# A change to a kernel

A Trainium2 kernel in raw Bass. Each change is traced through the code before it is run; then its result is given, and at the end why.

## The inputs

From the reference program:

~~~python
kernel_name = 'mk_prb_d1_jaxref_r8_0b5f7f'
~~~

The reference program's inputs, by name, type and shape:

~~~text
L0_attn_x: float32 [16, 256, 128]
L0_attn_Wqkv: float32 [128, 384]
L0_attn_bqkv: float32 [384]
L0_attn_Wout: float32 [128, 128]
L0_attn_bout: float32 [128]
L0_attn_omega: float32 [2, 16, 8, 32]
L0_attn_quad_nodes: float32 [2]
L0_attn_quad_weights: float32 [2]
L0_ffn_gamma_x: float32 [128]
L0_ffn_gamma_slot: float32 [128]
L0_ffn_slot_embeds: float32 [8, 64, 128]
L0_ffn_w1: float32 [128, 512]
L0_ffn_w2: float32 [512, 128]
~~~

## The kernel

This version passes the check below. Parts that the changes do not touch are left out, as marked.

~~~python
from contextlib import ExitStack
import concourse.bass as bass
from concourse import mybir
F32 = mybir.dt.float32
F32R = mybir.dt.float32r
F16 = mybir.dt.float16
BF16 = mybir.dt.bfloat16
ALU = mybir.AluOpType
ACT = mybir.ActivationFunctionType
AX_X = mybir.AxisListType.X
B, T, C = 16, 256, 128
HEADS, HD = 16, 8
R, M = 2, 32
GROUPS = HEADS // 4
QUADS = 4
TILES = T // 128
SLOTS = 512
NCH = SLOTS // 128
HID = 512
MCH = HID // 128
LN_EPS = 1e-5
NORM_FLOOR = 1e-24
VAR_FLOOR = NORM_FLOOR * LN_EPS / C
# ... lines 24 to 37 left out
def after(eng, sem, value):
    if isinstance(value, int) and value <= 0:
        return
    eng.wait_ge(sem, value)
def hold(eng, sem, value):
    if isinstance(value, int) and value <= 0:
        return
    eng.wait_ge(sem, value)
    eng.nop(nofuse=True)
def v_col(a):
    return (HD + 1) * (a % 2)
# ... lines 49 to 55 left out
def run_rows(eng, row):
    for u in range(2):
        row((0, u), u == 0, True, True)
    with eng.Fori(1, B // 2 - 1) as i:
        for u in range(2):
            row((i, u), False, True, True)
    for u in range(2):
        row((B // 2 - 1, u), False, u == 0, False)
def build(nc, x, Wqkv, bqkv, Wout, bout, omega, nodes, weights, gamma_x, gamma_slot, slot_embeds,
          w1, w2, out):
    with ExitStack() as ctx:
        def sb(name, shape, dt=F32):
            return ctx.enter_context(nc.sbuf_tensor(name, shape, dt))
        def pb(name, shape):
            return ctx.enter_context(nc.psum_tensor(name, shape, F32))
        def sem(name):
            return ctx.enter_context(nc.semaphore(name))
# ... lines 73 to 77 left out
        wqkv_lo = sb("wqkv_lo", [128, 384], F32R)
        w1_f = sb("w1_f", [128, HID])
        w1_hi = sb("w1_hi", [128, HID], F32R)
        w1_lo = sb("w1_lo", [128, HID], F32R)
        w2_sb = sb("w2_sb", [128, MCH, 128])
        wout_sb = sb("wout_sb", [128, 128])
        bqkv_bc = sb("bqkv_bc", [128, 384])
        bout_bc = sb("bout_bc", [128, 128])
        gx_bc = sb("gx_bc", [128, 128])
        gx_col = sb("gx_col", [128, 1])
# ... lines 88 to 98 stand in the diff
        om_scale = sb("om_scale", [128, R])
        coef = sb("coef", [128, 1])
        coef_pos = sb("coef_pos", [128, 1])
        coef_ln = sb("coef_ln", [128, 1])
        f_bias = sb("f_bias", [128, 1])
        f_low = sb("f_low", [128, 1])
        f_high = sb("f_high", [128, 1])
        omega_f = sb("omega_f", [128, GROUPS, 128])
        omega_st = sb("omega_st", [128, GROUPS, 128], F16)
        xin = sb("xin", [128, 2, TILES, C])
        xres = sb("xres", [128, 2, TILES, C])
        bn6 = sb("bn6", [128, TILES, 6])
        mv = sb("mv", [128, TILES, 2])
        small = sb("small", [128, 12, 64])
        junk = sb("junk", [128, NCH, C])
        xg = sb("xg", [128, 2, TILES, C + 1])
# ... lines 115 to 121 left out
        vw = sb("vw", [128, 2, TILES, HEADS, 32])
# ... lines 123 to 128 left out
        attn = sb("attn", [128, TILES, C])
# ... lines 130 to 133 left out
        comb_t = sb("comb_t", [128, NCH, T])
        slot_rs = sb("slot_rs", [128, 2, 2])
        slot_v = sb("slot_v", [128, NCH, 128])
        slot_hi = sb("slot_hi", [128, SLOTS], F32R)
        slot_lo = sb("slot_lo", [128, SLOTS], F32R)
        hid_t = sb("hid_t", [128, MCH, SLOTS])
        proc = sb("proc", [128, NCH, 129])
        comb_rs = sb("comb_rs", [128, TILES])
        ffn_res = sb("ffn_res", [128, 2, TILES, C])
        out_sb = sb("out_sb", [128, 2, TILES, C])
        p_s = pb("p_s", [128, 2, 512])
        p_t = pb("p_t", [128, 2, 512])
        x01 = pb("x01", [128, 2, 512])
        x23 = pb("x23", [128, 2, 512])
        d_qkv = sem("d_qkv")
# ... lines 149 to 154 stand in the diff
        d_bo = sem("d_bo")
        om_zero = sem("om_zero")
        d_x = [sem(f"d_x{u}") for u in range(2)]
        d_out = [sem(f"d_out{u}") for u in range(2)]
        pool_id = sem("pool_id")
        vz_const = sem("vz_const")
        wq_split = sem("wq_split")
        w1_split = sem("w1_split")
        gs_s = sem("gs_s")
        f_in = sem("f_in")
        f_root = sem("f_root")
        f_pos = sem("f_pos")
        f_ln = sem("f_ln")
        f_ok = sem("f_ok")
        om_s = sem("om_s")
        s_zero = sem("s_zero")
        se_ss = sem("se_ss")
        se_cl = sem("se_cl")
        se_a = sem("se_a")
        se_nw = sem("se_nw")
        se_ok = sem("se_ok")
        se_t = sem("se_t")
        se_h = sem("se_h")
# ... lines 178 to 239 left out
        fi_ok = sem("fi_ok")
        rf_ok = sem("rf_ok")
        o1_ok = sem("o1_ok")
        o2_ok = sem("o2_ok")
        VE, VL, VY, VT, SG, NQ, NM, NL, NY, NT, CS, CT_ = range(12)
        def stacked(a):
            return stack[:, :, :, :, :, a, :].rearrange("p j k g u d -> p (j k g u) d")
        def parted():
            return qk_n[:, :, :].rearrange("p j (h d) -> p (j h) d", d=16)
        def home(b, g):
# ... lines 250 to 259 stand in the diff
                                      omega[r].rearrange("(g q) d m -> q d g m", q=4)[2 * u + h]).then_inc(d_om, 16)
        def squares(eng, b):
            hold(eng, qkvs_ok, count(b, 1, 1))
            eng.tensor_tensor(qk_sq[:, :, :], qkv[:, :, 0:256], qkv[:, :, 0:256], ALU.mult).then_inc(sq_ok, 1)
        def qk_apply(eng, b):
            hold(eng, qk_nw, count(b, 3, 3))
            rn = small[:, NT, :].rearrange("p (j h a) -> p j h a", j=2, a=1).broadcast_to([128, 2, 32, HD])
            eng.tensor_tensor(qk_n[:, :, :].rearrange("p j (h d) -> p j h d", d=HD),
                              qkv[:, :, 0:256].rearrange("p j (h d) -> p j h d", d=HD), rn,
                              ALU.mult).then_inc(qkn_ok, 1)
        def stack_low(eng, b):
            hold(eng, sthi_ok, count(b, 1, 1))
            hold(eng, d_st, count(b, 16, 0))
            hold(eng, qkn_ok, count(b, 1, 1))
            eng.tensor_tensor(stacked(1), parted(), stacked(0), ALU.subtract).then_inc(stlo_ok, 1)
        block = ctx.enter_context(nc.Block())
        @block.sync
        def _(sp):
            def load_x(b, off):
                hold(sp, xg_ok, count(b, 1, -1))
                hold(sp, xr_ok, count(b, 1, -1))
                v = x[bass.ds(off, T), :].rearrange("(a p) c -> p a c", p=64)
                sp.dma_start(xin[0:64, b[1], :, :], v[:, 0:4:3, :]).then_inc(d_x[b[1]], 16)
                sp.dma_start(xin[64:128, b[1], :, :], v[:, 1:3, :]).then_inc(d_x[b[1]], 16)
            def store(b, off):
                hold(sp, o2_ok, count(b, 1, 1))
                v = out[bass.ds(off, T), :].rearrange("(a p) c -> p a c", p=64)
                sp.dma_start(v[:, 0:4:3, :], out_sb[0:64, b[1], :, :]).then_inc(d_out[b[1]], 16)
                sp.dma_start(v[:, 1:3, :], out_sb[64:128, b[1], :, :]).then_inc(d_out[b[1]], 16)
            def turn_stack(b):
                hold(sp, sthi_ok, count(b, 1, 1))
                hold(sp, stlo_ok, count(b, 1, 1))
                hold(sp, stcp_ok, count(b, 1, 1))
                hold(sp, ft_ok, count(b, 4, -4))
                hold(sp, fg_ok, count(b, 4, -4))
                sp.dma_start_transpose(stack_t[:, b[1], :, :, :, :].rearrange("p j k g t -> p (j k g) t"),
                                       stack[:, :, :, :, :, :, :].rearrange("p j k g u a d -> p (j k g u a d)")
                                       ).then_inc(d_st, 16)
            def place(b, k):
                i, u = b
                if isinstance(i, int):
                    return (2 * i + u + k) * T
                return sp.snap(i * (2 * T) + (u + k) * T)
            def spread(dst, src, n):
                return sp.dma_start(dst[:, :], src.rearrange("(a n) -> a n", a=1).broadcast_to([dst.shape[0], n]))
# ... lines 305 to 324 stand in the diff
            turn_stack((0, 0))
            def row(b, first, nxt, nxt2):
                if nxt2:
                    load_x(step(b, 2), place(b, 2))
                if not first:
                    turn_stack(b)
                if not first and not is_row(b, 1):
                    store(step(b, -2), place(b, -2))
            run_rows(sp, row)
            for u in range(2):
                store((B // 2 - 1, u), (B - 2 + u) * T)
            for u in range(2):
                sp.wait_ge(d_out[u], 16 * B)
        LATE = 2
        @block.gpsimd
        def _(pool):
            pool.memset(omega_f[:, :, :], 0.0).then_inc(om_zero, 1)
            pool.memset(stack[:, :, :, :, :, 3, :].rearrange("p j k g u d -> p (j k g u) d"), 0.0).then_inc(st_zero, 1)
            pool.memset(ident[:, :], 1.0).then_inc(pool_id, 1)
            pool.memset(causal[:, :], 1.0).then_inc(pool_id, 1)
            pool.wait_ge(pool_id, 2)
            pool.affine_select(out=ident[:, :], in_=ident[:, :], compare_op=ALU.is_equal, fill=0.0, base=0,
                               pattern=[[-1, 128]], channel_multiplier=1).then_inc(pool_id, 1)
            for o in (0, 256):
                last = pool.affine_select(out=causal[:, o:o + 128], in_=causal[:, o:o + 128], compare_op=ALU.is_ge,
                                          fill=0.0, base=0, pattern=[[1, 128]], channel_multiplier=-1)
            last.then_inc(pool_id, 1)
            pool.wait_ge(pool_id, 4)
            pool.memset(s_sb[:, 0, 0, :], 0.0).then_inc(s_zero, 1)
            pool.wait_ge(s_zero, 1)
            pool.memset(causal[0:64, 320:384], 0.0).then_inc(s_zero, 1)
            pool.memset(causal[64:128, 256:320], 1.0).then_inc(s_zero, 1)
            pool.wait_ge(s_zero, 3)
# ... lines 358 to 364 stand in the diff
                last = pool.memset(vw[:, :, :, QUADS * a:QUADS * a + QUADS, one:one + 1], 1.0)
            last.then_inc(vz_const, 1)
            pool.wait_ge(vz_const, 2)
            def residual(b):
                hold(pool, d_x[b[1]], landed(b, 1))
                hold(pool, o1_ok, count(b, 1, -1))
                pool.tensor_tensor(xres[:, b[1], :, :], xin[:, b[1], :, :],
                                   bout_bc[:, :].rearrange("p (a c) -> p a c", a=1).broadcast_to([128, TILES, C]),
                                   ALU.add).then_inc(xr_ok, 1)
            def place_v(b):
                hold(pool, qkvs_ok, count(b, 1, 1))
                hold(pool, cx_ok, count(b, 4, -4))
                for a in range(4):
                    heads = slice(QUADS * a, QUADS * a + QUADS)
                    c = 256 + 32 * a
                    last = pool.tensor_copy(vw[:, b[1], :, heads, v_col(a):v_col(a) + HD],
                                            qkv[:, :, c:c + 32].rearrange("p j (h d) -> p j h d", d=HD))
                last.then_inc(v_ok, 1)
            def mask_pair(b, p):
                hold(pool, ev_ok, count(b, 2, p - 5))
                v = s_sb[:, p, :, :].rearrange("p k (a t) -> p k a t", t=128)[:, :, 0:3:2, :]
                m = causal[:, :].rearrange("p (k a t) -> p k a t", k=1, t=128)[:, :, 0:3:2, :].broadcast_to(
                    [128, 2, 2, 128])
                pool.tensor_tensor(v, v, m, ALU.mult).then_inc(mb_ok, 1)
            def mask_b(b, p):
                hold(pool, eb_ok, count(b, 6, p + 1))
# ... lines 391 to 405 stand in the diff
                    mask_pair(bp, 6)
                    mask_pair(bp, 7)
                if nxt:
                    residual(b1)
                    squares(pool, b1)
                mask_b(b, 0)
                mask_b(b, 1)
                if nxt:
                    qk_apply(pool, b1)
                    stack_low(pool, b1)
                    place_v(b1)
# ... lines 417 to 420 left out
            run_rows(pool, row)
# ... lines 422 to 424 left out
            pool.tensor_tensor(v, v, m, ALU.mult).then_inc(mb_ok, 1)
        @block.scalar
        def _(act):
            def ln_exp(src, log, y, w, done, got):
                nc.scalar.activation(small[:, log, 0:w], small[:, src, 0:w], ACT.Ln).then_inc(done, 1)
                after(act, done, got)
                nc.scalar.activation(small[:, y, 0:w], small[:, log, 0:w], ACT.Exp, scale=-0.5).then_inc(done, 1)
# ... lines 432 to 434 left out
            def xt_high(b):
                after(act, tr_ok, count(b, 1, 1))
                src = p_t if is_row(b, 1) else x01
                nc.scalar.activation(xt_hi[:, b[1], :], src[:, 0, 0:T], ACT.Copy).then_inc(xth_ok, 1)
            def qk_root(b):
                after(act, red_ok, count(b, 2, 2))
                ln_exp(NM, NL, NY, 64, qk_a, count(b, 2, 1))
            def stack_high(b):
                after(act, qkn_ok, count(b, 1, 1))
                after(act, d_st, count(b, 16, 0))
                nc.scalar.activation(stacked(0), parted(), ACT.Copy).then_inc(sthi_ok, 1)
            def feature_exp(b, p):
                after(act, cl_ok, count(b, 8, p + 1))
                after(act, sb_ok, count(b, 8, p - 3))
                nc.scalar.activation(feat[:, p % 4, :], arg[:, p % 4, :], ACT.Exp, bias=f_bias[:, 0:1]).then_inc(fe_ok, 1)
            def evac_b(b, p):
                after(act, sb_ok, count(b, 8, p + 1))
                after(act, cx_ok, count(b, 4, p // 2 - 3))
                nc.scalar.activation(s_sb[:, p, 1, :], (p_s, p_t)[p % 2][:, 1, 0:384], ACT.Copy).then_inc(eb_ok, 1)
            def evac_pair(b, p):
# ... lines 455 to 457 left out
                nc.scalar.activation(s_sb[:, p, :, :], (p_s, p_t)[p % 2][:, :, 0:384], ACT.Copy).then_inc(ev_ok, 1)
            def ctx_copy(b, g):
                after(act, cx_ok, count(b, 4, 2 * g + 2))
                after(act, ct_ok, count(b, 1, 0))
                nc.scalar.activation(ctx_sb[:, g, :].rearrange("p (j t) -> p j t", j=TILES), home(b, g)[:, :, 384:512],
                                     ACT.Copy).then_inc(cs_ok, 1)
            def attn_copy(b):
                after(act, ab_ok, count(b, 1, 1))
                after(act, wo_ok, count(b, 1, 0))
                nc.scalar.activation(attn_t[:, :], x23[:, 1, 0:T], ACT.Copy).then_inc(as_ok, 1)
            def dispatch_exp(b):
                for j in range(TILES):
                    after(act, shd_ok, count(b, 2, j + 1))
                    nc.scalar.activation(disp[:, j, :], x01[:, j, :], ACT.Exp).then_inc(ed_ok, 1)
            def combine_exp(b):
                after(act, shc_ok, count(b, 1, 1))
                nc.scalar.activation(comb_t[:, :, :], x23[:, :, :], ACT.Exp).then_inc(ec_ok, 1)
            def slots_high(b):
                after(act, slt_ok, count(b, 1, 1))
                nc.scalar.activation(slot_hi[:, :], x01[:, 0, :], ACT.Copy).then_inc(slh_ok, 1)
            def gelu(b, half):
                after(act, hd_ok, count(b, 2, half + 1))
                nc.scalar.activation(hid_t[:, 2 * half:2 * half + 2, :], (x01, x23)[half][:, :, :],
                                     ACT.Gelu).then_inc(ge_ok, 1)
            def proc_copy(b, h):
                after(act, pr_ok, count(b, 2, h + 1))
                nc.scalar.activation(proc[:, 2 * h:2 * h + 2, 0:C],
                                     x01[:, h, 0:256].rearrange("p (c d) -> p c d", d=C), ACT.Copy).then_inc(prs_ok, 1)
            def spread(dst, src, n):
# ... lines 487 to 519 stand in the diff
                b1, b2, bp = step(b, 1), step(b, 2), step(b, -1)
                if first:
                    xt_high(b1)
                else:
                    evac_pair(bp, 6)
                    evac_pair(bp, 7)
                    ctx_copy(bp, 0)
                dispatch_exp(b)
                combine_exp(b)
                feature_exp(b, 0)
# ... lines 530 to 537 left out
                if not first:
                    ctx_copy(bp, 1)
                if nxt:
                    qk_root(b1)
# ... lines 542 to 552 left out
                if not first:
# ... lines 554 to 561 left out
            run_rows(act, row)
# ... lines 563 to 565 left out
            nc.scalar.activation(s_sb[:, 6, 1, :], p_s[:, 1, 0:384], ACT.Copy).then_inc(te_ok, 1)
# ... lines 567 to 569 left out
        def _(dve):
            def newton(src, y, t, w, done, base, extra):
                ys, ts = small[:, y, 0:w], small[:, t, 0:w]
                nc.vector.scalar_tensor_tensor(ts, ys, -0.5, ys, ALU.mult, ALU.mult).then_inc(done, 1)
                after(dve, done, count(base, 3, extra - 2))
                nc.vector.tensor_tensor(ts, ts, small[:, src, 0:w], ALU.mult).then_inc(done, 1)
                after(dve, done, count(base, 3, extra - 1))
                nc.vector.scalar_tensor_tensor(ts, ts, 1.5, ys, ALU.add, ALU.mult).then_inc(done, 1)
                after(dve, done, count(base, 3, extra))
            def ln_stats(b):
                after(dve, d_x[b[1]], landed(b, 1))
                for j in range(TILES):
                    last = nc.vector.bn_stats(bn6[:, j, :], xin[:, b[1], j, :])
                last.then_inc(ln_s, 1)
                hold(dve, ln_s, count(b, 3, 1))
                for j in range(TILES):
                    last = nc.vector.bn_aggr(mv[:, j, :], bn6[:, j, :])
                last.then_inc(ln_s, 1)
                after(dve, ln_s, count(b, 3, 2))
                nc.vector.tensor_scalar(small[:, VE, 0:2], mv[:, :, 1], LN_EPS, None, ALU.add)
                nc.vector.tensor_scalar(small[:, VE, 2:4], mv[:, :, 1], VAR_FLOOR, None, ALU.max).then_inc(ln_s, 1)
            def ln_apply(b):
# ... lines 592 to 595 left out
                for j in range(TILES):
                    last = nc.vector.tensor_scalar(xg[:, b[1], j, 0:C], xin[:, b[1], j, :], mv[:, j, 0:1],
                                                   small[:, VT, 2 + j:3 + j], ALU.subtract, ALU.mult)
                last.then_inc(xg_ok, 1)
                for j in range(TILES):
                    last = nc.vector.tensor_scalar(small[:, SG, j:j + 1], small[:, VT, j:j + 1],
                                                   small[:, VE, 2 + j:3 + j], small[:, VT, 2 + j:3 + j],
                                                   ALU.mult, ALU.mult)
                last.then_inc(sg_ok, 1)
            def xt_low(b):
                after(dve, xth_ok, count(b, 1, 1))
                src = p_t if is_row(b, 1) else x01
                nc.vector.tensor_tensor(xt_lo[:, b[1], :], src[:, 0, 0:T], xt_hi[:, b[1], :].bitcast(F32),
                                        ALU.subtract).then_inc(xtl_ok, 1)
            def qkv_bias(b):
                after(dve, sg_ok, count(b, 1, 1))
                after(dve, v_ok, count(b, 1, 0))
                after(dve, qkn_ok, count(b, 1, 0))
                for j in range(TILES):
                    after(dve, qkv_ok, count(b, 2, j + 1))
                    last = nc.vector.scalar_tensor_tensor(qkv[:, j, :], x23[:, j, 0:384], small[:, SG, j:j + 1],
                                                          bqkv_bc[:, :], ALU.mult, ALU.add)
                last.then_inc(qkvs_ok, 1)
            def qk_norms(b):
                after(dve, sq_ok, count(b, 1, 1))
                nc.vector.tensor_reduce(small[:, NQ, :], qk_sq[:, :, :].rearrange("p j (h d) -> p (j h) d", d=HD),
                                        AX_X, ALU.add).then_inc(red_ok, 1)
                after(dve, red_ok, count(b, 2, 1))
                nc.vector.tensor_scalar(small[:, NM, :], small[:, NQ, :], NORM_FLOOR, None,
                                        ALU.max).then_inc(red_ok, 1)
            def qk_newton(b):
                after(dve, qk_a, count(b, 2, 2))
                after(dve, red_ok, count(b, 2, 2))
                newton(NM, NY, NT, 64, qk_nw, b, 3)
# ... lines 630 to 636 left out
            def evac_a(b, p):
                after(dve, sa_ok, count(b, 8, p + 1))
                after(dve, cx_ok, count(b, 4, p // 2 - 3))
                nc.vector.tensor_tensor(s_sb[:, p, 0, :], (p_s, p_t)[p % 2][:, 0, 0:384], causal[:, :],
                                        ALU.mult).then_inc(ea_ok, 1)
            def ctx_norm(b):
                after(dve, ct_ok, count(b, 1, 1))
                t = x23[:, 0, :].rearrange("p (g j q r) -> p g j q r", g=2, j=TILES, q=QUADS)
                for j in range(TILES):
                    last = nc.vector.tensor_scalar(
                        den[:, j, :].rearrange("p (g k q) -> p g q k", g=2, q=QUADS),
                        t[:, :, j, :, HD:HD + 10:9], DEN_FLOOR, None, ALU.max)
                last.then_inc(dn_ok, 1)
# ... lines 650 to 653 left out
                for a in range(4):
                    rows = t[:, a // 2, :, :, v_col(a):v_col(a) + HD]
                    rn = rden[:, :, QUADS * a:QUADS * a + QUADS].rearrange("p j (q d) -> p j q d", d=1).broadcast_to(
                        [128, TILES, QUADS, HD])
                    last = nc.vector.tensor_tensor(
                        attn[:, :, 32 * a:32 * a + 32].rearrange("p j (q d) -> p j q d", d=HD), rows, rn, ALU.mult)
                last.then_inc(at_ok, 1)
            def token_maxima(b):
                after(dve, lt_ok, count(b, 2, 0))
                for j in range(TILES):
                    after(dve, lg_ok, count(b, 2, j + 1))
                    nc.vector.tensor_scalar(log_sb[:, j, :], x01[:, j, :], 1.0, LOWEST, ALU.mult, ALU.max,
                                            accum_out=maxima[:, 4 + j:5 + j]).then_inc(lc_ok, 1)
# ... lines 667 to 674 left out
            def slots_norm(b, half):
                after(dve, sl_ok, count(b, 2, half + 1))
                v = x01[:, half, 0:258].rearrange("p (c d) -> p c d", d=129)
                nc.vector.reciprocal(slot_rs[:, half, :], v[:, :, C]).then_inc(slr_ok, 1)
                after(dve, slr_ok, count(b, 2, half + 1))
                rs = slot_rs[:, half, :].rearrange("p (c d) -> p c d", d=1).broadcast_to([128, 2, C])
                nc.vector.tensor_tensor(slot_v[:, 2 * half:2 * half + 2, :], v[:, :, 0:C], rs,
                                        ALU.mult).then_inc(slv_ok, 1)
            def slots_low(b):
                after(dve, slh_ok, count(b, 1, 1))
                nc.vector.tensor_tensor(slot_lo[:, :], x01[:, 0, :], slot_hi[:, :].bitcast(F32),
                                        ALU.subtract).then_inc(sll_ok, 1)
            def add_experts(b):
                after(dve, fi_ok, count(b, 1, 1))
                v = x23[:, 0, 0:258].rearrange("p (j d) -> p j d", d=129)
                nc.vector.reciprocal(comb_rs[:, :], v[:, :, C]).then_inc(rf_ok, 1)
                after(dve, rf_ok, count(b, 1, 1))
                after(dve, xr_ok, count(b, 1, 1))
                for j in range(TILES):
                    last = nc.vector.scalar_tensor_tensor(ffn_res[:, b[1], j, :], v[:, j, 0:C], comb_rs[:, j:j + 1],
                                                          xres[:, b[1], j, :], ALU.mult, ALU.add)
                last.then_inc(o1_ok, 1)
            def add_attention(b):
                after(dve, wo_ok, count(b, 1, 1))
                after(dve, o1_ok, count(b, 1, 1))
                after(dve, d_out[b[1]], landed(b, 0))
                nc.vector.tensor_tensor(out_sb[:, b[1], :, :],
# ... lines 702 to 707 stand in the diff
            nc.vector.tensor_copy(wqkv_hi[:, :], wqkv_f[:, :]).then_inc(wq_split, 1)
            dve.wait_ge(wq_split, 1)
# ... lines 710 to 736 stand in the diff
            dve.wait_ge(se_nw, 1)
# ... lines 738 to 761 stand in the diff
                token_maxima(b)
                if first:
                    xt_low(b1)
                slot_maxima(b)
                if nxt2:
                    ln_stats(b2)
                clip(b, 0)
                clip(b, 1)
                clip(b, 2)
                slots_norm(b, 0)
                slots_norm(b, 1)
                clip(b, 3)
# ... lines 774 to 785 stand in the diff
                    qk_norms(b1)
                    qk_newton(b1)
                if nxt2:
                    ln_apply(b2)
                if nxt:
                    stack_again(b1)
                evac_a(b, 2)
                evac_a(b, 3)
                if not first:
# ... lines 795 to 802 left out
                if not first:
# ... lines 804 to 806 left out
            run_rows(dve, row)
            last_row = (B // 2 - 1, 1)
            for p, u, done in ((6, 0, sa_ok), (7, 0, sa_ok), (7, 1, sb_ok)):
                dve.wait_ge(done, 8 * (B - 1) + p + 1)
                nc.vector.tensor_tensor(s_sb[:, p, u, :], (p_s, p_t)[p % 2][:, u, 0:384], causal[:, :],
                                        ALU.mult).then_inc(tl_ok, 1)
# ... lines 813 to 815 left out
        def _(pe):
            def three(dst, a_hi, a_lo, w_hi, w_lo, start, stop):
                for i, (a, w) in enumerate(((a_hi, w_hi), (a_hi, w_lo), (a_lo, w_hi))):
                    mm = nc.tensor.matmul(dst, a, w, start=start and i == 0, stop=stop and i == 2,
                                          skip_group_check=True)
                return mm
            def transposes(b):
                after(pe, xg_ok, count(b, 1, 1))
                after(pe, prs_ok, count(b, 2, -3))
                dst = p_t if is_row(b, 1) else x01
                for j in range(TILES):
                    mm = nc.tensor.transpose(dst[:, 0, 128 * j:128 * j + 128], xg[:, b[1], j, 0:C], ident[:, :])
                mm.then_inc(tr_ok, 1)
            def qkv_product(b):
# ... lines 830 to 832 left out
                for j in range(TILES):
                    sl = slice(128 * j, 128 * j + 128)
                    three(x23[:, j, 0:384], xt_hi[:, b[1], sl], xt_lo[:, b[1], sl], wqkv_hi[:, :], wqkv_lo[:, :],
                          True, True).then_inc(qkv_ok, 1)
            def project(b, g):
# ... lines 838 to 849 left out
                for u, done in enumerate((ft_ok, fg_ok)):
                    rows = slice(64 * u, 64 * u + 64)
                    nc.tensor.matmul((p_s, p_t)[g % 2][:, u, :], omega_st[rows, g, :],
                                     stack_t[rows, b[1], :, :, g, :].rearrange("p j k t -> p k j t"), start=True,
                                     stop=True).then_inc(done, 1)
            def scores(b, p):
# ... lines 856 to 861 left out
                dst = (p_s, p_t)[p % 2]
                for keys, rows, lo, hi, o in BLOCKS:
                    for u, done in enumerate((sa_ok, sb_ok)):
                        f = feat[64 * u:64 * u + 64, p % 4, :]
                        mm = nc.tensor.matmul(dst[rows:rows + 64, u, o:o + hi - lo], f[:, T + keys:T + keys + 64],
# ... lines 867 to 869 left out
            def context(b, a):
                dst = home(b, a // 2)
                for kt, j in ((0, 0), (0, 1), (1, 1)):
                    for q in range(QUADS):
                        p = 2 * a + q // 2
                        o = 128 * (kt + j)
                        mm = nc.tensor.matmul(dst[32 * q:32 * q + 32, j, 384:512], vw[:, b[1], kt, QUADS * a + q, :],
# ... lines 877 to 879 left out
            def lump_low(b, last):
# ... lines 881 to 883 left out
                if last:
# ... lines 885 to 889 left out
            def lump_high(b, nxt, last):
                after(pe, ea_ok, count(b, 6, 6))
                if last:
# ... lines 893 to 926 left out
            def logits_tokens(b, nxt):
# ... lines 928 to 935 left out
                for j in range(TILES):
                    sl = slice(128 * j, 128 * j + 128)
                    three(x01[:, j, :], hi[:, sl], lo[:, sl], se_hi[:, :], se_lo[:, :], True, False).then_inc(lg_ok, 1)
            def logits_turned(b):
                after(pe, lc_ok, count(b, 2, 2))
                for c in range(NCH):
# ... lines 942 to 950 left out
            def shift(b):
                after(pe, mx_ok, count(b, 2, 2))
                for j in range(TILES):
                    for c in range(NCH):
                        mm = nc.tensor.matmul(x01[:, j, 128 * c:128 * c + 128],
                                              maxima[:, c:c + 1].broadcast_to([128, 128]), neg_ident[:, :],
                                              start=False, stop=True, skip_group_check=True)
                    mm.then_inc(shd_ok, 1)
                ni = neg_ident[:, :].rearrange("p (a t) -> p a t", a=1).broadcast_to([128, 2, 128])
                for h in range(2):
                    for j in range(TILES):
                        v = x23[:, h, :].rearrange("p (c t) -> p c t", c=2)[:, :, 128 * j:128 * j + 128]
                        mm = nc.tensor.matmul(v, maxima[:, 4 + j:5 + j].broadcast_to([128, 128]), ni,
                                              start=False, stop=True, skip_group_check=True)
                mm.then_inc(shc_ok, 1)
            def slot_sums(b, half):
                after(pe, ed_ok, count(b, 2, 2))
                for c in (2 * half, 2 * half + 1):
                    for j in range(TILES):
                        mm = nc.tensor.matmul(x01[:, half, 129 * (c % 2):129 * (c % 2) + 129],
# ... lines 971 to 973 left out
            def slots_transposed(b):
                after(pe, slv_ok, count(b, 2, 2))
                for c in range(NCH):
                    mm = nc.tensor.transpose(x01[:, 0, 128 * c:128 * c + 128], slot_v[:, c, :], ident[:, :])
                mm.then_inc(slt_ok, 1)
            def hidden(b, first, half):
# ... lines 980 to 982 left out
                elif not first:
# ... lines 984 to 986 left out
                for m in (2 * half, 2 * half + 1):
                    sl = slice(128 * m, 128 * m + 128)
                    mm = three((x01, x23)[half][:, m % 2, :], w1_hi[:, sl], w1_lo[:, sl], slot_hi[:, :],
                               slot_lo[:, :], True, True)
                mm.then_inc(hd_ok, 1)
            def processed_low(b):
                after(pe, ge_ok, count(b, 2, 1))
                for m in (0, 1):
                    for c in range(NCH):
                        o = 128 * (c % 2)
                        nc.tensor.matmul(x01[:, c // 2, o:o + 128], hid_t[:, m, 128 * c:128 * c + 128],
                                         w2_sb[:, m, :], start=(m == 0 and c % 2 == 0), stop=False,
                                         skip_group_check=True)
            def processed_high(b):
                after(pe, ge_ok, count(b, 2, 2))
                for c in range(NCH):
                    o = 128 * (c % 2)
                    for m in (2, 3):
                        mm = nc.tensor.matmul(x01[:, c // 2, o:o + 128], hid_t[:, m, 128 * c:128 * c + 128],
# ... lines 1006 to 1008 left out
            def combine(b):
                after(pe, ec_ok, count(b, 1, 1))
                after(pe, at_ok, count(b, 1, 0))
                for c in range(NCH):
                    if c % 2 == 0:
                        after(pe, prs_ok, count(b, 2, c // 2 + 1))
                    for j in range(TILES):
                        mm = nc.tensor.matmul(x23[:, 0, 129 * j:129 * j + 129], comb_t[:, c, 128 * j:128 * j + 128],
                                              proc[:, c, :], start=(c == 0 and j == 0), stop=(c == NCH - 1),
                                              skip_group_check=True)
                mm.then_inc(fi_ok, 1)
            b0 = (0, 0)
            pe.wait_ge(pool_id, 5)
            pe.wait_ge(s_zero, 1)
            for u in range(2):
                nc.tensor.matmul(p_s[:, u, 0:384], ident[:, :], s_sb[:, 0, 0, :], start=True, stop=True)
            transposes(b0)
            pe.wait_ge(wq_split, 2)
            qkv_product(b0)
            pe.wait_ge(se_ok, 1)
# ... lines 1029 to 1035 stand in the diff
                b1, b2, bp = step(b, 1), step(b, 2), step(b, -1)
                if first:
                    pe.wait_ge(se_h, 1)
                    pe.wait_ge(se_l, 1)
                logits_tokens(b, nxt)
                if first:
                    transposes(b1)
                else:
                    scores(bp, 6)
                    scores(bp, 7)
                logits_turned(b)
                if not first:
                    lump_low(bp, False)
                shift(b)
                if first:
                    pe.wait_ge(om_s, 3)
                project(b, 0)
                project(b, 1)
                slot_sums(b, 0)
                slot_sums(b, 1)
                if nxt:
                    qkv_product(b1)
                slots_transposed(b)
                scores(b, 0)
                scores(b, 1)
# ... lines 1061 to 1067 stand in the diff
                scores(b, 2)
                scores(b, 3)
                processed_low(b)
                if not first:
                    ctx_transposed(bp)
                project(b, 2)
                project(b, 3)
                processed_high(b)
                if not first:
                    attn_back(bp)
                combine(b)
                if not first:
# ... lines 1080 to 1084 left out
            run_rows(pe, row)
# ... lines 1086 to 1096 left out
def kernel(**inputs):
# ... lines 1098 to 1102 left out
    shapes = {'L0_attn_x': (B * T, C), 'L0_ffn_slot_embeds': (SLOTS, C)}
# ... lines 1104 to 1110 left out
    args.append(nc.dram_tensor("out_0_dram", (B * T, C), _mybir.dt.float32, kind="ExternalOutput").ap())
    build(nc, *args)
    r = _run(nc, [arrays], core_ids=[0])
    return r.results[0]["out_0_dram"].reshape(B, T, C)
~~~

## The check

Each version is built for the chip and then run in the instruction-level simulator with its race detector on. The run must end, and the outputs must be finite and agree with the reference within bounds. A version can fail by a data race, a semaphore race, a deadlock, NaN or inf, wrong values, a read of memory that it has not written, or a refusal by the build. The simulator fills memory that was never written with NaN and refuses most reads of bytes that still belong to an earlier tile.

## Change 1, to the kernel above

~~~diff
--- before.py
+++ after.py
@@ -88,11 +88,13 @@
         gs_bc = sb("gs_bc", [128, 128])
         gs_rt = sb("gs_rt", [128, 128])
         se_rows = sb("se_rows", [128, NCH, 128])
+        se_g = sb("se_g", [128, NCH, 128])
         se_n = sb("se_n", [128, NCH, 128])
         se_hi = sb("se_hi", [128, SLOTS], F32R)
         se_lo = sb("se_lo", [128, SLOTS], F32R)
         node_c = sb("node_c", [128, 1])
         weight_c = sb("weight_c", [128, 1])
+        weight_b = sb("weight_b", [128, R])
         weight_pos = sb("weight_pos", [128, 1])
         node_b = sb("node_b", [128, R])
         node_b2 = sb("node_b2", [128, R])
@@ -149,6 +151,10 @@
         d_rows = sem("d_rows")
         d_feat = sem("d_feat")
         d_om = sem("d_om")
+        d_dup = sem("d_dup")
+        d_gs = sem("d_gs")
+        f_col = sem("f_col")
+        se_gs = sem("se_gs")
         d_se = sem("d_se")
         d_w1 = sem("d_w1")
         d_late = sem("d_late")
@@ -250,10 +256,10 @@
             if g == 1:
                 return x23
             return x01 if is_row(b, B - 1) else p_s
-        def load_omega(eng, a):
+        def load_omega(eng):
             for u in range(2):
                 for h in range(2):
-                    row = 64 * u + 16 * a + HD * h
+                    row = 64 * u + HD * h
                     for r in range(R):
                         col = 64 * h + 32 * r
                         eng.dma_start(omega_f[row:row + HD, :, col:col + 32],
@@ -305,20 +311,19 @@
             first = x[0:T, :].rearrange("(a p) c -> p a c", p=64)
             sp.dma_start(xin[0:64, 0, :, :], first[:, 0:4:3, :]).then_inc(d_x[0], 16)
             sp.dma_start(wqkv_f[:, :], Wqkv).then_inc(d_qkv, 16)
-            spread(node_b, nodes, R).then_inc(d_feat, 16)
-            for dst, src in ((node_c, nodes), (weight_c, weights)):
-                for h in range(2):
-                    sp.dma_start(dst[64 * h:64 * h + 64, :],
-                                  src.rearrange("(r m n) -> r m n", m=1, n=1).broadcast_to([R, M, 1])
-                                  ).then_inc(d_feat, 16)
+            sp.dma_start(se_rows[:, :, :], slot_embeds.rearrange("(c p) d -> p c d", p=128)).then_inc(d_se, 16)
+            spread(gs_bc, gamma_slot, C).then_inc(d_gs, 16)
+            spread(gx_bc, gamma_x, C).then_inc(d_gs, 16)
             sp.wait_ge(om_zero, 1)
-            load_omega(sp, 0)
-            load_omega(sp, 1)
-            sp.dma_start(se_rows[:, :, :], slot_embeds.rearrange("(c p) d -> p c d", p=128)).then_inc(d_se, 16)
-            spread(gs_bc, gamma_slot, C).then_inc(d_se, 16)
+            load_omega(sp)
             load_x((0, 1), T)
+            sp.wait_ge(d_om, 16 * 8)
+            for u in range(2):
+                o = 64 * u
+                sp.dma_start(omega_f[o + 16:o + 32, :, :], omega_f[o:o + 16, :, :]).then_inc(d_dup, 16)
+            spread(bout_bc, bout, C).then_inc(d_bo, 16)
             sp.dma_start(w1_f[:, :], w1).then_inc(d_w1, 16)
-            spread(bout_bc, bout, C).then_inc(d_bo, 16)
+            sp.dma_start(gx_col[:, :], gamma_x.rearrange("(a n) -> a n", n=1)).then_inc(d_w1, 16)
             sp.dma_start(w2_sb[:, :, :], w2.rearrange("(c p) d -> p c d", p=128)).then_inc(d_late, 16)
             sp.dma_start(wout_sb[:, :], Wout).then_inc(d_late, 16)
             sp.wait_ge(st_zero, 1)
@@ -358,7 +363,6 @@
             pool.tensor_scalar(neg_ident[:, :], ident[:, :], -1.0, None, ALU.mult).then_inc(pool_id, 1)
             pool.memset(xg[:, :, :, C:C + 1], 1.0)
             pool.memset(proc[:, :, C:C + 1], 1.0)
-            pool.memset(vw[:, :, :, :, :], 0.0).then_inc(vz_const, 1)
             pool.wait_ge(vz_const, 1)
             for a in range(4):
                 one = v_col(a) + HD
@@ -391,15 +395,41 @@
                 v = s_sb[:, p, 1, :].rearrange("p (a t) -> p a t", t=128)[:, 0:3:2, :]
                 m = causal[:, :].rearrange("p (a t) -> p a t", t=128)[:, 0:3:2, :]
                 pool.tensor_tensor(v, v, m, ALU.mult).then_inc(mb_ok, 1)
-            pool.wait_ge(d_om, 16 * 16)
+            pool.wait_ge(d_feat, 32)
+            for k in range(4):
+                part = slice(32 * k, 32 * k + 32)
+                pool.tensor_copy(node_c[part, :], node_b[part, k % 2:k % 2 + 1])
+                last = pool.tensor_copy(weight_c[part, :], weight_b[part, k % 2:k % 2 + 1])
+            last.then_inc(f_col, 1)
+            pool.wait_ge(gs_s, 1)
+            pool.wait_ge(d_se, 16)
+            pool.tensor_tensor(se_g[:, :, :], se_rows[:, :, :],
+                               gs_rt[:, :].rearrange("p (a c) -> p a c", a=1).broadcast_to([128, NCH, C]),
+                               ALU.mult).then_inc(se_gs, 1)
+            pool.wait_ge(d_om, 16 * 8)
+            pool.wait_ge(d_dup, 32)
             pool.wait_ge(f_root, 1)
             for r in range(R):
                 v = omega_f[:, :, :].rearrange("p g (h r m) -> p (g h) r m", h=2, r=R)[:, :, r, :]
                 last = pool.tensor_scalar(v, v, om_scale[:, r:r + 1], None, ALU.mult)
             last.then_inc(om_s, 1)
-            place_v((0, 0))
+            pool.wait_ge(om_s, 1)
+            pool.tensor_copy(omega_st[:, :, :], omega_f[:, :, :]).then_inc(om_s, 1)
+            pool.wait_ge(om_s, 2)
+            for u in range(2):
+                o = 64 * u
+                last = pool.tensor_tensor(omega_st[o + 32:o + 48, :, :], omega_f[o:o + 16, :, :],
+                                          omega_st[o:o + 16, :, :], ALU.subtract)
+            last.then_inc(om_s, 1)
             pool.wait_ge(d_bo, 16)
             residual((0, 0))
+            place_v((0, 0))
+            pool.wait_ge(d_w1, 32)
+            pool.tensor_scalar(w1_f[:, :], w1_f[:, :], gx_col[:, 0:1], None, ALU.mult).then_inc(w1_split, 1)
+            pool.wait_ge(w1_split, 1)
+            pool.tensor_copy(w1_hi[:, :], w1_f[:, :]).then_inc(w1_split, 1)
+            pool.wait_ge(w1_split, 2)
+            pool.tensor_tensor(w1_lo[:, :], w1_f[:, :], w1_hi[:, :].bitcast(F32), ALU.subtract).then_inc(w1_split, 1)
             def row(b, first, nxt, nxt2):
                 b1, bp = step(b, 1), step(b, -1)
                 if not first:
@@ -487,33 +517,33 @@
                 return act.dma_start(dst[:, :], src.rearrange("(a n) -> a n", a=1).broadcast_to([dst.shape[0], n]))
             first = x[0:T, :].rearrange("(a p) c -> p a c", p=64)
             act.dma_start(xin[64:128, 0, :, :], first[:, 1:3, :]).then_inc(d_x[0], 16)
-            spread(gx_bc, gamma_x, C).then_inc(d_rows, 16)
-            act.dma_start(gx_col[:, :], gamma_x.rearrange("(a n) -> a n", n=1)).then_inc(d_w1, 16)
             spread(bqkv_bc, bqkv, 3 * C).then_inc(d_rows, 16)
+            spread(node_b, nodes, R).then_inc(d_feat, 16)
+            spread(weight_b, weights, R).then_inc(d_feat, 16)
             b0, b1 = (0, 0), (0, 1)
             nc.scalar.preload_act_table_set(LN_EXP)
             ln_root(b0)
             xt_high(b0)
+            act.wait_ge(d_se, 16)
+            for c in range(NCH):
+                last = nc.scalar.activation(junk[:, c, :], se_rows[:, c, :], ACT.Square,
+                                            accum_out=small[:, CS, c:c + 1])
+            last.then_inc(se_ss, 1)
+            act.wait_ge(se_cl, 1)
+            nc.scalar.activation(small[:, CT_, 4:8], small[:, CT_, 0:4], ACT.Ln).then_inc(se_a, 1)
+            act.wait_ge(se_a, 1)
+            nc.scalar.activation(small[:, CT_, 8:12], small[:, CT_, 4:8], ACT.Exp, scale=-0.5).then_inc(se_a, 1)
             act.wait_ge(f_in, 1)
             nc.scalar.activation(om_scale[:, :], node_b2[:, :], ACT.Sqrt)
             nc.scalar.activation(coef[:, :], weight_pos[:, :], ACT.Sqrt).then_inc(f_root, 1)
             nc.scalar.preload_act_table_set(LN_EXP)
+            qk_root(b0)
             act.wait_ge(f_pos, 1)
             nc.scalar.activation(coef_ln[:, :], coef_pos[:, :], ACT.Ln).then_inc(f_ln, 1)
-            act.wait_ge(d_se, 32)
-            for c in range(NCH):
-                last = nc.scalar.activation(junk[:, c, :], se_rows[:, c, :], ACT.Square,
-                                            accum_out=small[:, CS, c:c + 1])
-            last.then_inc(se_ss, 1)
-            qk_root(b0)
-            act.wait_ge(se_cl, 1)
-            nc.scalar.activation(small[:, CT_, 4:8], small[:, CT_, 0:4], ACT.Ln).then_inc(se_a, 1)
-            act.wait_ge(se_a, 1)
-            nc.scalar.activation(small[:, CT_, 8:12], small[:, CT_, 4:8], ACT.Exp, scale=-0.5).then_inc(se_a, 1)
+            act.wait_ge(se_t, 1)
+            nc.scalar.activation(se_hi[:, :], x01[:, 1, :], ACT.Copy).then_inc(se_h, 1)
             stack_high(b0)
             nc.scalar.activation(stacked(2), parted(), ACT.Copy).then_inc(stcp_ok, 1)
-            act.wait_ge(se_t, 1)
-            nc.scalar.activation(se_hi[:, :], x01[:, 1, :], ACT.Copy).then_inc(se_h, 1)
             ln_root(b1)
             act.wait_ge(f_ok, 1)
             def row(b, first, nxt, nxt2):
@@ -702,6 +732,7 @@
                                         x23[:, 1, 256:512].rearrange("p (j c) -> p j c", j=2), ffn_res[:, b[1], :, :],
                                         ALU.add).then_inc(o2_ok, 1)
             b0, b1 = (0, 0), (0, 1)
+            nc.vector.memset(vw[:, :, :, :, :], 0.0).then_inc(vz_const, 1)
             ln_stats(b0)
             ln_apply(b0)
             dve.wait_ge(d_qkv, 16)
@@ -710,27 +741,17 @@
             nc.vector.tensor_tensor(wqkv_lo[:, :], wqkv_f[:, :], wqkv_hi[:, :].bitcast(F32),
                                     ALU.subtract).then_inc(wq_split, 1)
             xt_low(b0)
-            dve.wait_ge(d_feat, 16 * 5)
+            dve.wait_ge(d_gs, 32)
+            nc.vector.scalar_tensor_tensor(gs_rt[:, :], gs_bc[:, :], float(C) ** 0.5, gx_bc[:, :], ALU.mult,
+                                           ALU.mult).then_inc(gs_s, 1)
+            dve.wait_ge(se_ss, 1)
+            nc.vector.tensor_scalar(small[:, CT_, 0:4], small[:, CS, 0:4], NORM_FLOOR, None, ALU.max).then_inc(se_cl, 1)
+            dve.wait_ge(d_feat, 32)
+            dve.wait_ge(f_col, 1)
             nc.vector.tensor_scalar(node_b2[:, :], node_b[:, :], 0.0, 2.0, ALU.max, ALU.mult)
             nc.vector.tensor_scalar(weight_pos[:, :], weight_c[:, :], 0.0, 1.0 / M, ALU.max, ALU.mult).then_inc(f_in, 1)
             nc.vector.tensor_scalar(f_low[:, :], node_c[:, :], -CLIP, None, ALU.add)
             nc.vector.tensor_scalar(f_high[:, :], node_c[:, :], CLIP, None, ALU.add)
-            dve.wait_ge(d_rows, 32)
-            qkv_bias(b0)
-            dve.wait_ge(f_root, 1)
-            nc.vector.tensor_scalar(coef_pos[:, :], coef[:, :], 1e-30, None, ALU.max).then_inc(f_pos, 1)
-            squares(dve, b0)
-            qk_norms(b0)
-            dve.wait_ge(d_se, 32)
-            nc.vector.scalar_tensor_tensor(gs_rt[:, :], gs_bc[:, :], float(C) ** 0.5, gx_bc[:, :], ALU.mult,
-                                           ALU.mult).then_inc(gs_s, 1)
-            dve.wait_ge(se_ss, 1)
-            nc.vector.tensor_scalar(small[:, CT_, 0:4], small[:, CS, 0:4], NORM_FLOOR, None, ALU.max).then_inc(se_cl, 1)
-            qk_newton(b0)
-            qk_apply(dve, b0)
-            dve.wait_ge(om_s, 1)
-            nc.vector.tensor_copy(omega_st[:, :, :], omega_f[:, :, :]).then_inc(om_s, 1)
-            stack_low(dve, b0)
             dve.wait_ge(se_a, 2)
             ys, ts = small[:, CT_, 8:12], small[:, CT_, 12:16]
             nc.vector.scalar_tensor_tensor(ts, ys, -0.5, ys, ALU.mult, ALU.mult).then_inc(se_nw, 1)
@@ -738,24 +759,26 @@
             nc.vector.tensor_tensor(ts, ts, small[:, CT_, 0:4], ALU.mult).then_inc(se_nw, 1)
             dve.wait_ge(se_nw, 2)
             nc.vector.scalar_tensor_tensor(ts, ts, 1.5, ys, ALU.add, ALU.mult).then_inc(se_nw, 1)
+            dve.wait_ge(d_rows, 16)
+            qkv_bias(b0)
+            squares(dve, b0)
+            qk_norms(b0)
             dve.wait_ge(se_nw, 3)
-            dve.wait_ge(gs_s, 1)
-            for c in range(NCH):
-                last = nc.vector.scalar_tensor_tensor(se_n[:, c, :], se_rows[:, c, :], small[:, CT_, 12 + c:13 + c],
-                                                      gs_rt[:, :], ALU.mult, ALU.mult)
-            last.then_inc(se_ok, 1)
+            dve.wait_ge(se_gs, 1)
+            nc.vector.tensor_tensor(se_n[:, :, :], se_g[:, :, :],
+                                    small[:, CT_, 12:16].rearrange("p (c a) -> p c a", a=1).broadcast_to([128, NCH, C]),
+                                    ALU.mult).then_inc(se_ok, 1)
+            dve.wait_ge(f_root, 1)
+            nc.vector.tensor_scalar(coef_pos[:, :], coef[:, :], 1e-30, None, ALU.max).then_inc(f_pos, 1)
+            qk_newton(b0)
+            qk_apply(dve, b0)
             ln_stats(b1)
-            dve.wait_ge(om_s, 2)
-            for u in range(2):
-                o = 64 * u
-                last = nc.vector.tensor_tensor(omega_st[o + 32:o + 48, :, :], omega_f[o:o + 16, :, :],
-                                               omega_st[o:o + 16, :, :], ALU.subtract)
-            last.then_inc(om_s, 1)
-            dve.wait_ge(f_ln, 1)
-            nc.vector.tensor_tensor(f_bias[:, :], coef_ln[:, :], node_c[:, :], ALU.subtract).then_inc(f_ok, 1)
             dve.wait_ge(se_h, 1)
             nc.vector.tensor_tensor(se_lo[:, :], x01[:, 1, :], se_hi[:, :].bitcast(F32),
                                     ALU.subtract).then_inc(se_l, 1)
+            stack_low(dve, b0)
+            dve.wait_ge(f_ln, 1)
+            nc.vector.tensor_tensor(f_bias[:, :], coef_ln[:, :], node_c[:, :], ALU.subtract).then_inc(f_ok, 1)
             ln_apply(b1)
             def row(b, first, nxt, nxt2):
                 b1, b2, bp = step(b, 1), step(b, 2), step(b, -1)
@@ -774,12 +797,6 @@
                 if nxt:
                     qkv_bias(b1)
                 slots_low(b)
-                if first:
-                    dve.wait_ge(d_w1, 32)
-                    nc.vector.tensor_scalar(w1_hi[:, :], w1_f[:, :], gx_col[:, 0:1], None, ALU.mult).then_inc(w1_split, 1)
-                    dve.wait_ge(w1_split, 1)
-                    nc.vector.scalar_tensor_tensor(w1_lo[:, :], w1_f[:, :], gx_col[:, 0:1], w1_hi[:, :].bitcast(F32),
-                                                   ALU.mult, ALU.subtract).then_inc(w1_split, 1)
                 evac_a(b, 0)
                 evac_a(b, 1)
                 if nxt:
@@ -1029,7 +1046,7 @@
             for c in range(NCH):
                 mm = nc.tensor.transpose(x01[:, 1, 128 * c:128 * c + 128], se_n[:, c, :], ident[:, :])
             mm.then_inc(se_t, 1)
-            for u in (0, 1, 0, 1):
+            for u in range(2):
                 nc.tensor.matmul(p_s[:, u, 0:384], ident[:, :], s_sb[:, 0, 0, :], start=True, stop=True)
             pe.wait_ge(vz_const, 2)
             def row(b, first, nxt, nxt2):
@@ -1061,7 +1078,7 @@
                 if not first:
                     lump_high(bp, nxt, False)
                 if first:
-                    pe.wait_ge(w1_split, 2)
+                    pe.wait_ge(w1_split, 3)
                     pe.wait_ge(d_late, 16 * LATE)
                 hidden(b, first, 0)
                 hidden(b, first, 1)
~~~

### Trace

1. The hunks, in the diff's order.
- New tiles `se_g` and `weight_b`; new semaphores `d_dup`, `d_gs`, `f_col`, `se_gs`.
- `load_omega` loses `a` and writes rows `64*u + HD*h`, with 8 DMAs on `d_om`.
- SP: the `nodes` and `weights` loads leave. `gs_bc` and `gx_bc` go on `d_gs`; two SBUF-to-SBUF DMAs in `omega_f` go on `d_dup`; `gx_col` goes on `d_w1`.
- Pool: the `vw` zero memset leaves.
- Pool gains the copies into `node_c` and `weight_c` (`f_col`), the `se_g` product, the `omega_st` copy and subtract (`om_s`), and the `w1` split in three steps. `residual` now precedes `place_v`.
- ACT loads `bqkv_bc` (`d_rows`), `node_b` and `weight_b` (`d_feat`). The slot norm moves ahead of the Sqrt pair, and `se_hi` ahead of `stack_high`.
- DVE takes the `vw` memset, reorders its prologue, forms `se_n` from `se_g`, and loses the omega and `w1` work.
- PE runs two warm-up matmuls in place of four and waits for `w1_split` 3.

2. DMA counts. `d_om`: 2·2·2 = 8 DMAs, 128, waited as `16 * 8` by SP and Pool. `d_dup`: 2 DMAs, 32. `d_gs`: 32. `d_se`: one DMA, 16, waited by ACT and Pool. `d_feat`: 32. `d_rows`: one DMA, 16. `d_w1`: `w1_f` and `gx_col`, 32. `d_late` is unchanged. Every wait names the full total, so partial increments cannot meet it.

3. Omega rows. The loads fill rows 0:8, 8:16, 64:72, 72:80 after `om_zero`. The old `a = 1` loads put the same data 16 rows higher. The copy `omega_f[o + 16:o + 32]` from `omega_f[o:o + 16]` reproduces that, zeros included, after `sp.wait_ge(d_om, 16 * 8)`. Does the in-place scaling overtake the copy's read? `pool.wait_ge(d_dup, 32)` stands before it.

4. `node_c` and `weight_c`. The old DMA gave partitions 0:32 entry 0, 32:64 entry 1, then the same again from 64. The loop k = 0..3 takes column 0, 1, 0, 1 for quadrants 0..3, which matches. Source and destination share partitions. `f_col` rides on the last copy (k = 3, partitions 96:128) only. The Trainium skill's page "GPSIMD Engine Reference" warns that consecutive Pool instructions are no barrier between cores, but also states that an instruction completes only when all eight cores have finished, idle cores sending a dummy request. Each core takes its instructions in turn, so the earlier quadrants are done by then. DVE reads after `dve.wait_ge(f_col, 1)`.

5. `vz_const`. The DVE memset raises it to 1, Pool waits for 1, writes the ones columns and raises it to 2. PE and Pool wait for 2, which requires both. `place_v` follows Pool's own wait for 2.

6. `se_g`. `gs_rt` is written after `d_gs` 32 and raises `gs_s`. Pool waits for `gs_s` 1 and `d_se` 16. DVE waits for `se_gs` 1 and `se_nw` 3. The product is rows × `gs_rt` × inverse norm, the same three factors as before. `gx_bc` was formerly covered by `d_rows`; lines 592 to 595 and 830 to 832 are left out, and no printed line other than the `gs_rt` one reads it.

7. Is there a cycle in the new order? ACT: `ln_root`, `xt_high`, squares (`se_ss`), wait `se_cl`, `se_a` 2, wait `f_in`, `f_root`, `qk_root` (`red_ok` 2), wait `f_pos`, wait `se_t`, `stack_high`. DVE: `gs_s`, `se_cl`, wait `f_col`, `f_in`, wait `se_a` 2, `qkv_bias`, `qk_norms`, wait `se_gs`, `se_ok`, wait `f_root`, `f_pos`, `qk_newton`, `qk_apply`, wait `se_h`, `stack_low`. Pool: `f_col`, `se_gs` (needs `gs_s` and `d_se`), wait `f_root`, omega work. PE: `qkv_product`, wait `se_ok`, `se_t`. Each wait is raised at an earlier point of this joint order. SP's new wait needs only `om_zero`, Pool's first instruction. `load_x((0, 1), T)` holds on `count(b, 1, -1)`, which by its use elsewhere (row × per + extra) is 0 for row 1. No cycle forms.

8. PSUM `x01`. `se_t` transposes write bank 1 while `xt_high` and `xt_low` read bank 0. ACT reads bank 1 after `se_t`, DVE after `se_h`, PE rewrites it after `se_h` and `se_l`. The accesses are chained.

9. `om_s`. Pool raises 1, waits 1, raises 2, waits 2, raises 3; PE waits for 3. The order is sound. The subtract has `omega_f` (F32) and `omega_st` (F16) as inputs at partition o = 0 or 64, and its output at o + 32. Is a shifted output legal on Pool? The same GPSIMD page says core k owns partitions 16k to 16k+15 for ordinary elementwise work, which would put input on core 0 and output on core 2. Its connectivity table also gives core 0 reach to 32–47, though core 4 reaches only 0–15 and 64–79. The Trainium skill does not say whether the builder accepts the shift or the mixed dtypes. This stays an open risk of refusal.

10. The `w1` split. Step one scales `w1_f` in place after `d_w1` 32. Step two, `pool.tensor_copy(w1_hi[:, :], w1_f[:, :])`, writes an F32R tile. Step three writes `w1_lo`, also F32R, as `w1_f` minus `w1_hi` read as F32. Waits 1 and 2 order them, and PE waits for 3. The arithmetic equals the old form: hi = round(w·g), lo = w·g − hi. Every other F32R tile here (`wqkv_hi`, `xt_hi`, `slot_hi`, `se_hi` and their lows) is written by DVE or ACT; these are the first F32R outputs on Pool. The Trainium skill does not say whether GpSimd compute may write float32r. If the copy did not round, lo would be zero. No Pool operand lies in PSUM.

11. Waits that left with removed blocks. DVE no longer waits on `gs_s`, and no longer reads `gs_rt` or `se_rows`. `f_low` and `f_high` carry no increment, as before, and many later DVE increments and self-waits precede `clip`. ACT's `junk` and `small[:, CS]` writes precede DVE's read through `se_ss`. `residual((0, 0))` keeps its holds on `d_bo` and `d_x`. `f_bias` reads `node_c` after the `f_col` wait and `coef_ln` after `f_ln`. `weight_b` is written by ACT's DMA before Pool's read at `d_feat` 32.

12. Space grows by `se_g`, 4·128·4 = 2048 bytes a partition, plus 8 bytes and four semaphores; the total cannot be formed from the printed lines.

13. Weighing. Counts, values and order close on printed lines, with no race and no cycle found. What remains is the legality of Pool's shifted subtract and its F32R outputs, which no printed line or stated rule decides against. The riskiest new access is the SBUF-to-SBUF copy in `omega_f` against the in-place scaling, closed by `sp.wait_ge(d_om, 16 * 8)` and `pool.wait_ge(d_dup, 32)`. The forecast is a pass, with a refusal by the build as the nearest alternative.

Verdict before the run: it passes the check (chance of passing: 57 in 100).

### Result

The version failed with a data race.

~~~text
RaceCondition: Serialization hazard (Pool instruction with Q7 core 0 reading SBUF partitions 32-47 then Pool instruction with Q7 core 2 reading SBUF partitions 32-47): the earlier instruction is Pool instruction #26 and engine Pool is only synchronized with Pool instructions through #22 when the current instruction issues; two Q7 cores both reading, or both writing, the same 16 SBUF partitions at the same time can corrupt data and hang the Pool engine (seen on trn2 hardware). Make the Pool engine wait for the earlier instruction's completion before it issues the current one.
Earlier instruction:
I-287 :  PL TensorCopy out=[dt.float32@weight_c_set+32:[[1, 32], [1, 1]]] in=[dt.float32@weight_b_set+65:[[2, 32], [1, 1]]] 
Current instruction:
I-294 :  PL TensorTensor wait:S[d_se]>=16 out=[dt.float32@se_g_set:[[512, 128], [1, 512]]] in=[dt.float32@se_rows_set:[[512, 128], [1, 512]], dt.float32@gs_rt_set:[[128, 128], [0, 4], [1, 128]]] op=AluOpType.mult  update:S[se_gs]++1
~~~

## Trying a fix

The message pairs I-287, the k = 1 copy of `weight_b` into `weight_c`, with I-294, the full-width `se_g` product. Pool counts its cores from an operand's start partition, so core 0 serves partitions 32-47 in the copy (start 32) and core 2 serves them in the product (start 0). `f_col` is raised after the loop, but only DVE waits for it; Pool waits for `gs_s` and `d_se`, which say nothing of its copies. Moving these copies to Pool set this off. Pool has to wait for `f_col` before its next full-width instruction; waiting there covers all quadrants. The `omega_st` subtract repeats the slip: with u = 1 core 0 reads 64-79 and writes 96-111, which cores 4 and 6 serve in `residual((0, 0))`, and nothing waits for `om_s` 3 on Pool.

~~~diff
--- before.py
+++ after.py
@@ -402,4 +402,5 @@
                 last = pool.tensor_copy(weight_c[part, :], weight_b[part, k % 2:k % 2 + 1])
             last.then_inc(f_col, 1)
+            pool.wait_ge(f_col, 1)
             pool.wait_ge(gs_s, 1)
             pool.wait_ge(d_se, 16)
@@ -422,4 +423,5 @@
                                           omega_st[o:o + 16, :, :], ALU.subtract)
             last.then_inc(om_s, 1)
+            pool.wait_ge(om_s, 3)
             pool.wait_ge(d_bo, 16)
             residual((0, 0))
~~~

Both waits name totals that Pool's own preceding instructions reach, `f_col` 1 and `om_s` 3, so neither can deadlock or change a count. Each core runs its share in order, so completion of the last partial instruction covers the earlier ones. The later Pool work printed is full width. Space is unchanged. What remains is a fault hidden behind the first, in the shifted subtract or in the F32R writes of the `w1` split; that risk is modest. Chance of passing: 85 in 100.

The patched version passed the check.

The run confirms that the first wait removes the reported hazard and that no further fault shows in the simulator; the patched version was not run on a chip. It cures the fault by ordering Pool's work, and the whole change stands. Given up is the overlap of the partial instructions' tails with the product and `residual`. The `om_s` wait also covers u = 0, whose writes to 32-47 the try leaves out; no run tested it alone.

## Why change 1 failed

The deciding rule comes from the message: two cores must not both read, or both write, the same 16 partitions without order between them, even in different tensors. It says that this can corrupt data and hang the engine, as seen on trn2 hardware. Before the change `node_c` and `weight_c` were filled by DMAs and the `omega_st` subtract ran on DVE, so neither gave a Q7 core a shifted share of the partitions.

The trace in hindsight. Step 4 visited the loop but tested only the DVE reader: "Each core takes its instructions in turn, so the earlier quadrants are done by then." That argument serves a reader behind `f_col`; the step never asked which core serves which partitions in Pool's own next instruction. Step 6 listed "Pool waits for `gs_s` 1 and `d_se` 16" without noting that neither orders Pool behind its copies. The code that passed before the change showed the pattern: the part-partition memsets `causal[0:64, 320:384]` and `causal[64:128, 256:320]` are followed by `pool.wait_ge(s_zero, 3)`.

Step 9 took core k to own partitions 16k to 16k+15, which is false for an operand that does not start at partition 0. Its "The order is sound" skipped the unguarded step from the subtracts to `residual`. Step 13's "no race" was false, and it named the copy in `omega_f` as the riskiest access. The two refusal risks did not come true: the patched version keeps the shifted subtract and the F32R outputs on Pool, and it passed. That speaks for the build and the simulator, not for the chip. The counts of steps 2, 3 and 12 hold.

To carry over. When a change adds or moves a Pool compute instruction, count the cores of each operand from that operand's start partition. Where an earlier and a later Pool instruction give the same 16 partitions to different cores, and both read or both write them, check that Pool waits for the earlier one's completion before it issues the later one, even where the tensors differ. The semaphore may be on that instruction or, as with `f_col` here, on a later Pool instruction whose completion covers it. Where both instructions give those partitions to the same core, this rule asks for no wait. A wait by another engine does not give that order, and a Pool wait on another engine's semaphore gives it only if that engine had waited for the instruction, itself or through another engine's waits, before raising it; here the DVE raises `gs_s` before it waits on `f_col`.
